# A change to a kernel

A Trainium2 kernel in Tile. Each change is traced through the code before it is run; then its result is given, and at the end why.

## The inputs

From the reference program:

~~~python
kernel_name = 'mk_hybrid_d2_jaxref_r8_a6b881'
~~~

The reference program's inputs, by name, type and shape:

~~~text
L0_attn_a_x: float32 [2, 1024, 128]
L0_attn_a_Wq: float32 [128, 128]
L0_attn_a_bq: float32 [128]
L0_attn_a_Wk: float32 [128, 128]
L0_attn_a_bk: float32 [128]
L0_attn_a_Wv: float32 [128, 128]
L0_attn_a_bv: float32 [128]
L0_attn_a_Wo: float32 [128, 128]
L0_attn_a_bo: float32 [128]
L0_attn_b_wqk: float32 [128, 128]
L0_attn_b_wov: float32 [128, 128]
L0_ffn_gate_w: float32 [8, 128]
L0_ffn_w1: float32 [8, 128, 128]
L0_ffn_b1: float32 [8, 128]
L0_ffn_w2: float32 [8, 128, 128]
L0_ffn_b2: float32 [8, 128]
L0_ffn_w3: float32 [8, 128, 128]
L0_ffn_b3: float32 [8, 128]
L0_ffn_sw1: float32 [256, 128]
L0_ffn_sw2: float32 [256, 128]
L0_ffn_sw3: float32 [128, 256]
L1_attn_a_Wq: float32 [128, 128]
L1_attn_a_bq: float32 [128]
L1_attn_a_Wk: float32 [128, 128]
L1_attn_a_bk: float32 [128]
L1_attn_a_Wv: float32 [128, 128]
L1_attn_a_bv: float32 [128]
L1_attn_a_Wo: float32 [128, 128]
L1_attn_a_bo: float32 [128]
L1_attn_a_pos_emb: float32 [1, 8, 125]
L1_attn_b_qA: float32 [4, 4, 4]
L1_attn_b_qS: float32 [4, 32, 32]
L1_attn_b_qb: float32 [128]
L1_attn_b_kA: float32 [4, 4, 4]
L1_attn_b_kS: float32 [4, 32, 32]
L1_attn_b_kb: float32 [128]
L1_attn_b_vA: float32 [4, 4, 4]
L1_attn_b_vS: float32 [4, 32, 32]
L1_attn_b_vb: float32 [128]
L1_attn_b_oA: float32 [4, 4, 4]
L1_attn_b_oS: float32 [4, 32, 32]
L1_attn_b_ob: float32 [128]
L1_attn_b_g1: float32 [128]
L1_attn_b_b1: float32 [128]
L1_attn_b_g2: float32 [128]
L1_attn_b_b2: float32 [128]
L1_ffn_Wqkv: float32 [6, 128, 3072]
L1_ffn_q_scale: float32 [6, 64]
L1_ffn_k_scale: float32 [6, 64]
L1_ffn_Wo: float32 [6, 1024, 128]
L1_ffn_ln_g: float32 [6, 128]
L1_ffn_ln_b: float32 [6, 128]
L1_ffn_W1: float32 [6, 128, 682]
L1_ffn_b1: float32 [6, 682]
L1_ffn_W2: float32 [6, 341, 128]
L1_ffn_b2: float32 [6, 128]
~~~

## The kernel

This version passes the check below. Parts that the changes do not touch are left out, as marked.

~~~python
import math
from contextlib import ExitStack
import numpy as np
import concourse.bass as bass
import concourse.tile as tile
from concourse import mybir
from concourse.bass import ds, ts
F32 = mybir.dt.float32
BF16 = mybir.dt.bfloat16
AF = mybir.ActivationFunctionType
ALU = mybir.AluOpType
AX = mybir.AxisListType
PSUM = bass.MemoryType.PSUM
P = 128
B, N, D = 2, 1024, 128
T = B * N
NBLK = T // 512
EPS = 1e-5
NEG = -1e30
HEADS, DH, WIN = 16, 8, 64
E = 8
DEPTH, LH, LD, LW = 6, 16, 64, 32
INNER = LH * LD
DI = int(D * 4 * 2 / 3)
QK_SCALE = 8.0
GT = 256
HALO = 32
XW = HALO + N + 4
EARLY = ("attn_a0", "ffn0", "attn_b0", "ffn0", "attn_a1")
LATE = ("ffn1", "attn_b1", "ffn1")
class Net:
    def __init__(self, ctx, tc, t):
        self.tc, self.nc, self.t = tc, tc.nc, t
        self.cpool = ctx.enter_context(tc.tile_pool(name="const", bufs=1))
        self.small = ctx.enter_context(tc.tile_pool(name="small", bufs=4))
        self.lnp = ctx.enter_context(tc.tile_pool(name="lnp", bufs=2))
        self.xt = [self.cpool.tile([P, 512], F32, tag=f"xt{i}", name=f"xt{i}") for i in range(NBLK)]
        self.ident = self.load("ident", [P, P])
        self.eps = self.cpool.tile([P, 1], F32, tag="eps", name="eps")
        self.nc.gpsimd.memset(self.eps, EPS)
    def load(self, name, shape, pool=None, src=None, eng=None, tag=None):
        pool = pool or self.cpool
        w = pool.tile(shape, F32, tag=tag or name, name=f"{name}_sb")
        (eng or self.nc.sync).dma_start(w, self.t[name] if src is None else src)
        return w
    def load_rows(self, name, n, pool):
        return self.load(name, [P, n], pool, self.t[name].partition_broadcast(P))
    def load_early(self, pool):
        t = self.t
        def get(name):
            return self.load(name, list(t[name].shape), pool)
        self.w = {n: get(n) for n in ("a0", "a0_mask", "f0", "f0_sel", "b0", "b0_mask", "a1")}
        self.w["a0_bv"] = self.load_rows("a0_bv", D, pool)
        self.w["a1_rows"] = self.load_rows("a1_rows", 3 * D, pool)
    def read_x(self):
        nc = self.nc
        with self.tc.tile_pool(name="rx", bufs=2) as sb, self.tc.tile_pool(
            name="rxp", bufs=2, space=PSUM
        ) as ps:
            for b in range(NBLK):
                xn = sb.tile([P, 4, P], F32, tag="xn", name=f"xin{b}")
                nc.sync.dma_start(xn, self.t["x"][ts(b, 512), :].rearrange("(c p) d -> p c d", p=P))
                tp = ps.tile([P, 4, P], F32, tag="tp", name=f"xinp{b}")
                for c in range(4):
                    nc.tensor.transpose(tp[:, c, :], xn[:, c, :], self.ident)
                nc.scalar.copy(self.xt[b], tp.rearrange("p c d -> p (c d)"))
    def write_x(self):
        nc = self.nc
        with self.tc.tile_pool(name="wx", bufs=2) as sb, self.tc.tile_pool(
            name="wxp", bufs=2, space=PSUM
        ) as ps:
            for b in range(NBLK):
                tp = ps.tile([P, 4, P], F32, tag="tp", name=f"xoutp{b}")
                for c in range(4):
                    nc.tensor.transpose(tp[:, c, :], self.xt[b][:, ts(c, P)], self.ident)
                xn = sb.tile([P, 4, P], F32, tag="xn", name=f"xout{b}")
                nc.vector.tensor_copy(xn, tp)
                nc.sync.dma_start(self.t["out"][ts(b, 512), :].rearrange("(c p) d -> p c d", p=P), xn)
    def norm(self, src, dst, ps, key, gain=None, bias=None):
        nc = self.nc
        tp = ps.tile([P, 4, P], F32, tag="tp", name=f"ln_in_{key}")
        for c in range(4):
            nc.tensor.transpose(tp[:, c, :], src[:, ts(c, P)], self.ident)
        st = self.small.tile([P, 4, 6], F32, tag="ln_st", name=f"ln_st_{key}")
        mv = self.small.tile([P, 4, 2], F32, tag="ln_mv", name=f"ln_mv_{key}")
# ... lines 86 to 88 left out
        rs = self.small.tile([P, 4], F32, tag="ln_rs", name=f"ln_rs_{key}")
        nc.scalar.activation(rs, mv[:, :, 1], AF.Sqrt, bias=self.eps)
        nc.vector.reciprocal(rs, rs)
        xn = self.lnp.tile([P, 4, P], F32, tag="ln_xn", name=f"ln_xn_{key}")
# ... lines 93 to 96 left out
        tq = ps.tile([P, 4, P], F32, tag="tp", name=f"ln_out_{key}")
        for c in range(4):
            nc.tensor.transpose(tq[:, c, :], xn[:, c, :], self.ident)
        flat = tq.rearrange("p c d -> p (c d)")
        if gain is None:
            nc.scalar.copy(dst, flat)
        else:
            nc.scalar.activation(dst, flat, AF.Identity, bias=bias, scale=gain)
    def to_psum(self, ps, tag, src, name, n=4):
        tp = ps.tile([P, 4, P], F32, tag=tag, name=name)
        for c in range(n):
            self.nc.tensor.transpose(tp[:, c, :], src(c), self.ident)
        return tp
    def attn_a0(self, key):
        nc, tc = self.nc, self.tc
        scale = 1.0 / math.sqrt(DH)
        with ExitStack() as ctx:
            wp = ctx.enter_context(tc.tile_pool(name="a0w", bufs=1))
            sb = ctx.enter_context(tc.tile_pool(name="a0s", bufs=2))
            ps = ctx.enter_context(tc.tile_pool(name="a0ps", bufs=2, space=PSUM))
            w, bv, mask = self.w["a0"], self.w["a0_bv"], self.w["a0_mask"]
            wqk = w[:, 0:1024].rearrange("p (s g e) -> p s g e", s=2, g=4)
            wv, wo = w[:, 1024:1152], w[:, 1152:1280]
            bqk = w[:, 1280:1288].rearrange("p (s g) -> p s g", s=2)
            bo = w[:, 1288:1289]
            def blk(b, k):
                return slice(WIN + 512 * k, WIN + 512 * (k + 1))
            xn, qT, kT, v = [], [], [], []
            for b in range(B):
                xn.append(wp.tile([P, WIN + N], F32, tag=f"xn{b}", name=f"a0xn{b}"))
                qT.append(wp.tile([P, 4, N], F32, tag=f"q{b}", name=f"a0q{b}"))
                kT.append(wp.tile([P, 4, WIN + N], F32, tag=f"k{b}", name=f"a0k{b}"))
                v.append(wp.tile([P, N // WIN, D], F32, tag=f"v{b}", name=f"a0v{b}"))
                nc.gpsimd.memset(xn[b][:, 0:WIN], 0.0)
                nc.gpsimd.memset(kT[b][:, :, 0:WIN], 0.0)
            for b in range(B):
                for k in range(2):
                    self.norm(self.xt[2 * b + k], xn[b][:, blk(b, k)], ps, f"{key}_{b}_{k}")
                    for g in range(4):
                        pq = ps.tile([P, 512], F32, tag="sc", name=f"a0pq{b}{k}{g}", bufs=4)
                        nc.tensor.matmul(pq, wqk[:, 0, g, :], xn[b][:, blk(b, k)], start=True, stop=True)
                        nc.scalar.activation(
                            qT[b][:, g, ts(k, 512)], pq, AF.Identity, bias=bqk[:, 0, g : g + 1]
                        )
                        pk = ps.tile([P, 512], F32, tag="sc", name=f"a0pk{b}{k}{g}", bufs=4)
                        nc.tensor.matmul(pk, wqk[:, 1, g, :], xn[b][:, blk(b, k)], start=True, stop=True)
                        nc.vector.tensor_scalar(
                            kT[b][:, g, blk(b, k)], pk, bqk[:, 1, g : g + 1], None, ALU.add
                        )
                    for c4 in range(2 * k, 2 * k + 2):
                        pv = ps.tile([P, 4, D], F32, tag="sc", name=f"a0pv{b}{c4}", bufs=4)
                        for c in range(4):
                            nc.tensor.matmul(
                                pv[:, c, :], xn[b][:, ds(WIN * (4 * c4 + c), 2 * WIN)], wv,
                                start=True, stop=True,
                            )
                        nc.vector.tensor_tensor(
                            v[b][:, ts(c4, 4), :], pv, bv[:, None, :].to_broadcast([P, 4, D]), ALU.add
                        )
            for b in range(B):
                for k in range(2):
                    oT = sb.tile([P, 512], F32, tag="oT", name=f"a0oT{b}{k}")
                    for a in range(4 * k, 4 * k + 4):
                        self.chunk_attention(b, a, qT[b], kT[b], v[b], oT[:, ts(a - 4 * k, P)], mask, scale, sb, ps)
                    y = ps.tile([P, 512], F32, tag="y", name=f"a0y{b}{k}", bufs=1)
                    nc.tensor.matmul(y, wo, oT, start=True, stop=True)
                    x = self.xt[2 * b + k]
                    nc.vector.scalar_tensor_tensor(x, y, bo, x, ALU.add, ALU.add)
    def chunk_attention(self, b, a, qT, kT, v, oT, mask, scale, sb, ps):
        nc = self.nc
        pr = sb.tile([P, 16, P], F32, tag="pr", name=f"a0pr{b}{a}")
        mx = self.small.tile([P, 16], F32, tag="mx16", name=f"a0mx{b}{a}")
        for j in range(4):
            sc = ps.tile([P, 4, P], F32, tag="sc", name=f"a0sc{b}{a}{j}", bufs=4)
            rows = slice(32 * j, 32 * j + DH)
            for c in range(2):
                t0 = P * a + WIN * c
                for g in range(4):
                    nc.tensor.matmul(
                        sc[ts(c, WIN), g, :], qT[rows, g, ds(t0, WIN)], kT[rows, g, ds(t0, 2 * WIN)],
                        start=True, stop=True,
                    )
            s, m = pr[:, ts(j, 4), :], mx[:, ts(j, 4)]
            src = sc
            if a == 0:
                nc.vector.tensor_tensor(s, sc, mask[:, None, :].to_broadcast([P, 4, P]), ALU.add)
                src = s
            nc.vector.tensor_reduce(m, src, AX.X, ALU.max)
            nc.vector.tensor_tensor(s, src, m[:, :, None].to_broadcast([P, 4, P]), ALU.subtract)
        nc.scalar.activation(pr, pr, AF.Exp, scale=scale)
        sm = self.small.tile([P, 16], F32, tag="sm16", name=f"a0sm{b}{a}")
        nc.vector.tensor_reduce(sm, pr, AX.X, ALU.add)
        nc.vector.reciprocal(sm, sm)
        nc.gpsimd.tensor_tensor(pr, pr, sm[:, :, None].to_broadcast([P, 16, P]), ALU.mult)
        av = ps.tile([P, D], F32, tag="av", name=f"a0av{b}{a}", bufs=1)
        for j in range(4):
            tp = self.to_psum(ps, "tp", lambda g: pr[:, 4 * j + g, :], f"a0tp{b}{a}{j}")
            pT = sb.tile([P, 4, P], F32, tag="pT", name=f"a0pT{b}{a}{j}", bufs=4)
            nc.scalar.copy(pT, tp)
            for g in range(4):
                cols = ts(4 * g + j, DH)
                for c in range(2):
                    nc.tensor.matmul(
                        av[ts(c, WIN), cols], pT[:, g, ts(c, WIN)], v[:, 2 * a + c, cols],
                        start=True, stop=True,
                    )
        o = sb.tile([P, D], F32, tag="o", name=f"a0o{b}{a}")
        nc.vector.tensor_copy(o, av)
        tp = ps.tile([P, 4, P], F32, tag="tp", name=f"a0to{b}{a}")
        nc.tensor.transpose(tp[:, 0, :], o, self.ident)
        nc.scalar.copy(oT, tp[:, 0, :])
    def ffn0(self, key):
        nc, tc = self.nc, self.tc
        NT = T // P
        with ExitStack() as ctx:
            cp = ctx.enter_context(tc.tile_pool(name=f"f0c_{key}", bufs=1))
            sb = ctx.enter_context(tc.tile_pool(name=f"f0s_{key}", bufs=3))
            ps = ctx.enter_context(tc.tile_pool(name=f"f0ps_{key}", bufs=2, space=PSUM))
            w, wsel = self.w["f0"], self.w["f0_sel"]
            w123 = w[:, 0 : 3 * E * P].rearrange("p (s e h) -> p s e h", s=3, e=E)
            o = 3 * E * P
            sw1, sw2, sw3 = (w[:, ds(o + 256 * i, 256)] for i in range(3))
            gate = w[:, ds(o + 768, E)]
            b1, b2 = w[:, ds(o + 776, E)], w[:, ds(o + 784, E)]
            desc = w[:, ds(o + 792, E)]
            spread, b3 = wsel[:, 0], wsel[:, 1]
            xn = []
            lg = ps.tile([P, NT, E], F32, tag="m", name=f"lg_{key}", bufs=4)
            for k in range(NBLK):
                x = cp.tile([P, 512], F32, tag=f"xn{k}", name=f"f0xn_{key}_{k}")
                self.norm(self.xt[k], x, ps, f"{key}_{k}")
                for c in range(4):
                    nc.tensor.matmul(lg[:, 4 * k + c, :], x[:, ts(c, P)], gate, start=True, stop=True)
                xn.append(x)
            def tl(name, shape=(P, NT, E)):
                return cp.tile(list(shape), F32, tag=name, name=f"{name}_{key}")
            def over_e(v):
                return v[:, :, None].to_broadcast([P, NT, E])
            s, m, sel = tl("s"), tl("m", (P, NT)), tl("sel", (P, NT, 2 * E))
            nc.vector.tensor_reduce(m, lg, AX.X, ALU.max)
# ... lines 237 to 241 left out
            one, two, cand, rest = tl("one"), tl("two"), tl("cand"), tl("rest")
            dbc = desc[:, None, :].to_broadcast([P, NT, E])
            for left, hot in ((s, one), (rest, two)):
                nc.vector.tensor_reduce(m, left, AX.X, ALU.max)
# ... lines 246 to 253 left out
            for k in range(NBLK):
                tp = ps.tile([P, 4, P], F32, tag="tp", name=f"f0ts_{key}_{k}")
                for c in range(4):
                    nc.tensor.matmul(
                        tp[0 : 2 * E, c, :], sel[:, 4 * k + c, :], self.ident, start=True, stop=True
                    )
                sT = sb.tile([2 * E, 512], F32, tag="sT", name=f"f0sT_{key}_{k}", bufs=2)
                nc.scalar.copy(sT, tp[0 : 2 * E].rearrange("p c t -> p (c t)"))
                yz = ps.tile([P, 512], F32, tag="yz", name=f"f0yz_{key}_{k}")
                def mm(name, *pairs):
                    out = ps.tile([P, 512], F32, tag="m", name=f"f0{name}_{key}_{k}", bufs=4)
                    for n, (l, r) in enumerate(pairs):
                        nc.tensor.matmul(out, l, r, start=(n == 0), stop=(n == len(pairs) - 1))
                    return out
                for c in range(2):
                    p1 = mm(f"s1{c}", (sw1[:, ts(c, P)], xn[k]))
                    p2 = mm(f"s2{c}", (sw2[:, ts(c, P)], xn[k]))
                    g = sb.tile([P, 512], F32, tag="h", name=f"f0g_{key}_{k}_{c}")
# ... lines 272 to 274 left out
                for e in range(E):
                    pb = mm(f"b{e}", (spread[:, e, :], sT))
                    xe = sb.tile([P, 512], F32, tag="xe", name=f"f0x_{key}_{k}_{e}")
                    nc.vector.tensor_tensor(xe, pb, xn[k], ALU.mult)
                    ph = mm(f"h{e}", (w123[:, 0, e, :], xe))
                    h = sb.tile([P, 512], F32, tag="h", name=f"f0h_{key}_{k}_{e}")
                    nc.scalar.activation(h, ph, AF.Silu, bias=b1[:, e : e + 1])
                    p3 = mm(f"x3{e}", (w123[:, 2, e, :], xe), (b3[:, e, :], sT))
                    x3 = sb.tile([P, 512], F32, tag="x3", name=f"f0x3_{key}_{k}_{e}")
                    nc.scalar.copy(x3, p3)
                    p2 = mm(f"x2{e}", (w123[:, 1, e, :], h))
                    nc.vector.scalar_tensor_tensor(x3, p2, b2[:, e : e + 1], x3, ALU.add, ALU.mult)
                    nc.tensor.matmul(yz, self.ident, x3, start=False, stop=(e == E - 1))
                nc.vector.tensor_tensor(self.xt[k], yz, self.xt[k], ALU.add)
    def attn_b0(self, key):
        nc, tc = self.nc, self.tc
        with ExitStack() as ctx:
            cp = ctx.enter_context(tc.tile_pool(name="b0c", bufs=1))
            sb = ctx.enter_context(tc.tile_pool(name="b0s", bufs=2))
            ps = ctx.enter_context(tc.tile_pool(name="b0ps", bufs=2, space=PSUM))
            wqk, wov = self.w["b0"][:, 0:D], self.w["b0"][:, D : 2 * D]
            causal = self.w["b0_mask"]
            xn = [cp.tile([P, N], F32, tag=f"xn{b}", name=f"b0xn{b}") for b in range(B)]
            qT = [cp.tile([P, N], F32, tag=f"q{b}", name=f"b0q{b}") for b in range(B)]
            xw = [cp.tile([P, N // P, D], F32, tag=f"xw{b}", name=f"b0xw{b}") for b in range(B)]
            for b in range(B):
                for k in range(2):
                    x = xn[b][:, ts(k, 512)]
                    self.norm(self.xt[2 * b + k], x, ps, f"{key}_{b}_{k}")
                    pq = ps.tile([P, 512], F32, tag="tp", name=f"b0pq{b}{k}")
                    nc.tensor.matmul(pq, wqk, x, start=True, stop=True)
                    nc.scalar.copy(qT[b][:, ts(k, 512)], pq)
                    pw = ps.tile([P, 4, D], F32, tag="tp", name=f"b0pw{b}{k}")
                    for c in range(4):
                        nc.tensor.matmul(pw[:, c, :], x[:, ts(c, P)], wov, start=True, stop=True)
                    nc.vector.tensor_copy(xw[b][:, ts(k, 4), :], pw)
            for b in range(B):
                for i in range(N // P):
                    n = P * (i + 1)
                    sc = ps.tile([P, N], F32, tag="sc", name=f"b0sc{b}{i}")
                    for c in range(0, n, 512):
                        m = min(512, n - c)
                        nc.tensor.matmul(
                            sc[:, ds(c, m)], qT[b][:, ts(i, P)], xn[b][:, ds(c, m)], start=True, stop=True
                        )
                    nc.vector.tensor_tensor(sc[:, ts(i, P)], sc[:, ts(i, P)], causal, ALU.add)
                    mx = self.small.tile([P, 1], F32, tag="bmx", name=f"b0mx{b}{i}")
                    nc.vector.tensor_reduce(mx, sc[:, 0:n], AX.X, ALU.max, negate=True)
                    pr = sb.tile([P, N], F32, tag="pr", name=f"b0pr{b}{i}")
                    sm = self.small.tile([P, 1], F32, tag="bsm", name=f"b0sm{b}{i}")
                    nc.scalar.activation(pr[:, 0:n], sc[:, 0:n], AF.Exp, bias=mx, accum_out=sm)
                    nc.vector.reciprocal(sm, sm)
                    y = ps.tile([P, D], F32, tag="y", name=f"b0y{b}{i}", bufs=1)
                    for c in range(0, i + 1, 4):
                        m = min(4, i + 1 - c)
                        tp = self.to_psum(ps, "tp", lambda j: pr[:, ts(c + j, P)], f"b0tp{b}{i}{c}", m)
                        pT = sb.tile([P, 4, P], F32, tag="pT", name=f"b0pT{b}{i}{c}", bufs=3)
                        nc.vector.tensor_copy(pT[:, 0:m, :], tp[:, 0:m, :])
                        for j in range(m):
                            nc.tensor.matmul(
                                y, pT[:, j, :], xw[b][:, c + j, :], start=(c + j == 0), stop=(c + j == i)
                            )
                    o = sb.tile([P, D], F32, tag="o", name=f"b0o{b}{i}")
                    nc.vector.tensor_scalar(o, y, sm, None, ALU.mult)
                    tp = ps.tile([P, 4, P], F32, tag="tp", name=f"b0to{b}{i}")
                    nc.tensor.transpose(tp[:, 0, :], o, self.ident)
                    x = self.xt[2 * b + i // 4][:, ts(i % 4, P)]
                    nc.vector.tensor_tensor(x, tp[:, 0, :], x, ALU.add)
    def pair_dots(self, sb, qkv, key):
        nc = self.nc
        dots = sb.tile([P, 2, 2, P], F32, tag="dots", name=f"dots_{key}", bufs=1)
        for s in range(2):
            for t in range(2):
                pd = sb.tile([P, 8, P], F32, tag="pd", name=f"pd_{key}_{s}{t}")
                nc.gpsimd.tensor_tensor(
                    pd, qkv[:, ts(s, 8), 0:D], qkv[:, ts(t, 8), D : 2 * D], ALU.mult
                )
                nc.vector.tensor_reduce(
                    dots[:, s, t, :], pd.rearrange("p c (h d) -> p (c h) d", d=DH), AX.X, ALU.add
                )
        return dots
    def pair_mix(self, sb, qkv, weight, key):
        nc = self.nc
        out = sb.tile([P, 16, D], F32, tag="mix", name=f"mix_{key}", bufs=1)
        def split(x):
            return x.rearrange("p c (h d) -> p c h d", d=DH)
        for s in range(2):
            part = sb.tile([P, 8, D], F32, tag="pd", name=f"part_{key}_{s}")
            dst = out[:, ts(s, 8), :]
            for t, (eng, to) in enumerate(((nc.vector, dst), (nc.gpsimd, part))):
                wt = weight(s, t).rearrange("p (c h) -> p c h", h=HEADS)
                eng.tensor_tensor(
                    split(to), split(qkv[:, ts(t, 8), 2 * D : 3 * D]),
                    wt[:, :, :, None].to_broadcast([P, 8, HEADS, DH]), ALU.mult,
                )
            nc.vector.tensor_tensor(dst, dst, part, ALU.add)
        return out
    def attn_a1(self, key):
        nc, tc = self.nc, self.tc
        scale = 1.0 / DH**0.5
        with ExitStack() as ctx:
            cp = ctx.enter_context(tc.tile_pool(name="a1c", bufs=1))
            sb = ctx.enter_context(tc.tile_pool(name="a1s", bufs=2))
            ps = ctx.enter_context(tc.tile_pool(name="a1ps", bufs=2, space=PSUM))
            w, rows = self.w["a1"], self.w["a1_rows"]
            wqkv, wo, bq, bo = w[:, 0:384], w[:, 384:512], w[:, 512:513], w[:, 513:514]
            emb, heads = w[:, 514:517], w[:, 517:533]
            pe = cp.tile([P, 3, HEADS], F32, tag="pe", name="a1pe")
            nc.gpsimd.tensor_tensor(
                pe, emb[:, :, None].to_broadcast([P, 3, HEADS]),
                heads[:, None, :].to_broadcast([P, 3, HEADS]), ALU.mult,
            )
            qkv = cp.tile([P, 16, 3 * D], F32, tag="qkv", name="a1qkv")
            li = cp.tile([P, 3, 16, HEADS], F32, tag="li", name="a1li")
            for k in range(NBLK):
                x = sb.tile([P, 512], F32, tag="xn", name=f"a1xn{k}")
                self.norm(self.xt[k], x, ps, f"{key}_{k}")
                pq = ps.tile([P, 512], F32, tag="pj", name=f"a1pq{k}", bufs=3)
                nc.tensor.matmul(pq, wqkv[:, 0:D], x, start=True, stop=True)
                qT = sb.tile([P, 512], F32, tag="qT", name=f"a1qT{k}")
                nc.scalar.activation(qT, pq, AF.Identity, bias=bq)
                pl = ps.tile([P, 4, 3, HEADS], F32, tag="pj", name=f"a1pl{k}", bufs=3)
                for c in range(4):
                    nc.tensor.matmul(pl[:, c], qT[:, ts(c, P)], pe, start=True, stop=True)
                nc.scalar.copy(li[:, :, ts(k, 4), :], pl.rearrange("p c n h -> p n c h"))
                for c in range(4):
                    pj = ps.tile([P, 3 * D], F32, tag="pj", name=f"a1pj{k}{c}", bufs=3)
# ... lines 402 to 404 left out
            def tl(name, n=2):
                return cp.tile([P, n, P], F32, tag=name, name=f"a1{name}")
            gate = cp.tile([P, 2, 2, P], F32, tag="gate", name="a1gate")
# ... lines 408 to 424 left out
            pr = cp.tile([P, 2, 2, P], F32, tag="pr", name="a1pr")
# ... lines 426 to 428 left out
            for k in range(NBLK):
                tp = self.to_psum(ps, "tp", lambda c: mix[:, 4 * k + c, :], f"a1to{k}")
                oT = sb.tile([P, 512], F32, tag="qT", name=f"a1oT{k}")
                nc.scalar.copy(oT, tp.rearrange("p c t -> p (c t)"))
                y = ps.tile([P, 512], F32, tag="pj", name=f"a1y{k}", bufs=3)
                nc.tensor.matmul(y, wo, oT, start=True, stop=True)
                nc.vector.scalar_tensor_tensor(self.xt[k], y, bo, self.xt[k], ALU.add, ALU.add)
    def attn_b1(self, key):
# ... lines 437 to 440 left out
        with ExitStack() as ctx:
            cp = ctx.enter_context(tc.tile_pool(name="b1c", bufs=1))
            sb = ctx.enter_context(tc.tile_pool(name="b1s", bufs=2))
            ps = ctx.enter_context(tc.tile_pool(name="b1ps", bufs=2, space=PSUM))
# ... lines 445 to 448 left out
            w = cp.tile([P, 4, 4, 32], F32, tag="w", name="b1w")
            for n in range(4):
                to = w if n == 0 else sb.tile([P, 4, 4, 32], F32, tag="wn", name=f"b1w{n}")
# ... lines 452 to 459 left out
            qkv = cp.tile([P, 16, 3 * D], F32, tag="qkv", name="b1qkv")
            for k in range(NBLK):
                x = sb.tile([P, 512], F32, tag="xn", name=f"b1xn{k}")
                self.norm(self.xt[k], x, ps, f"{key}_{k}")
                xq = cp.tile([P, 512], F32, tag=f"qn{k}", name=f"b1qn{k}")
                self.norm(x, xq, ps, f"{key}_{k}q", col[:, 0:1], col[:, 1:2])
                qn.append(xq)
                for c in range(4):
                    pj = ps.tile([P, 3 * D], F32, tag="pj", name=f"b1pj{k}{c}", bufs=3)
# ... lines 469 to 480 left out
            z = cp.tile([P, 2, P], F32, tag="z", name="b1z")
# ... lines 482 to 487 left out
            for k in range(NBLK):
                tp = self.to_psum(ps, "tp", lambda c: mix[:, 4 * k + c, :], f"b1to{k}")
                nc.vector.tensor_tensor(qn[k], tp.rearrange("p c t -> p (c t)"), qn[k], ALU.add)
                o = sb.tile([P, 512], F32, tag="xn", name=f"b1o{k}")
                self.norm(qn[k], o, ps, f"{key}_{k}o", col[:, 2:3], col[:, 3:4])
                y = ps.tile([P, 512], F32, tag="pj", name=f"b1y{k}", bufs=3)
# ... lines 494 to 496 left out
    def ffn1(self, key):
        nc, tc, t = self.nc, self.tc, self.t
        with ExitStack() as ctx:
            def pool(name, bufs, **kw):
                return ctx.enter_context(tc.tile_pool(name=f"{name}_{key}", bufs=bufs, **kw))
# ... lines 502 to 511 left out
            wide = cp.tile([P, 2, 512], BF16, tag="wide", name=f"wide_{key}")
# ... lines 513 to 516 left out
            identb = cp.tile([P, P], BF16, tag="identb", name=f"identb_{key}")
            nc.vector.tensor_copy(identb, self.ident)
            def new_x(b, name):
                x = xp.tile([P, XW], F32, tag=f"x{b}", name=f"x_{key}_{b}_{name}")
                nc.gpsimd.memset(x[:, 0 : HALO + 1], 0.0)
                return x
            xs = [new_x(b, "in") for b in range(B)]
            for b in range(B):
                for k in range(2):
                    src = hp.tile([P, 512], F32, tag="fxn", name=f"xn_{key}_{b}_{k}")
                    self.norm(self.xt[2 * b + k], src, ps, f"{key}_{b}_{k}")
                    nc.vector.tensor_copy(xs[b][0:64, ds(HALO + 512 * k, 512)], src[0:64, :])
                    nc.vector.tensor_copy(xs[b][64:128, ds(HALO + 1 + 512 * k, 512)], src[64:128, :])
            def add_to(dst, src, y, t0, n, bias=None):
                for lo, col in ((0, HALO + t0), (64, HALO + 1 + t0)):
                    rows = slice(lo, lo + 64)
                    if bias is None:
                        nc.vector.tensor_tensor(
                            dst[rows, ds(col, n)], y[rows, :], src[rows, ds(col, n)], ALU.add
                        )
                    else:
                        nc.vector.scalar_tensor_tensor(
                            dst[rows, ds(col, n)], y[rows, :], bias[rows, :],
                            src[rows, ds(col, n)], ALU.add, ALU.add,
                        )
            for i in range(DEPTH):
                wqkv = wp.tile([P, 3 * INNER], F32, tag="wqkv", name=f"wqkv_{key}_{i}")
                for c in range(3):
                    nc.sync.dma_start(wqkv[:, ts(c, INNER)], t["Wqkv"][i, :, ts(c, INNER)])
                wo = wp.tile([P, 8, D], F32, tag="wo", name=f"wo_{key}_{i}", bufs=1)
                nc.sync.dma_start(wo, t["Wo"][i].rearrange("(c p) e -> p c e", p=P))
                w1 = wp.tile([P, 2 * DI], F32, tag="w1", name=f"w1_{key}_{i}", bufs=1)
                nc.sync.dma_start(w1, t["W1"][i])
                w2 = wp.tile([P, 3, D], F32, tag="w2", name=f"w2_{key}_{i}", bufs=1)
                nc.sync.dma_start(w2[:, 0:2, :], t["W2"][i, 0:256, :].rearrange("(c p) e -> p c e", p=P))
                nc.sync.dma_start(w2[0 : DI - 256, 2, :], t["W2"][i, 256:DI, :])
                rows = wp.tile([P, 4 * LD], F32, tag="qks", name=f"qks_{key}_{i}", bufs=1)
                nc.sync.dma_start(rows, t["qk_scale"][i : i + 1, :].partition_broadcast(P))
                rot = wp.tile([P, 8, 4 * LD], F32, tag="rot", name=f"rot_{key}_{i}", bufs=1)
# ... lines 556 to 582 left out
    def local_attention(self, key, x0, x1, g, last, wqkv, wo, rot, band, qp, sp, ps, add_to):
        nc = self.nc
        NT = GT // P
        base = GT * g
        identb, wide = band
        kT = qp.tile([P, 8, HALO + GT], F32, tag="kT", name=f"kT_{key}")
        qT = [
            qp.tile([P, 8, P], F32, tag="qT", name=f"qT_{key}_{a}", bufs=3) for a in range(NT)
# ... lines 591 to 596 left out
        ss = self.small.tile([P, NT, 32], F32, tag="ss", name=f"ss_{key}")
        raws = []
        for a in range(NT):
            raw = qp.tile([P, 2 * INNER], F32, tag="raw", name=f"raw_{key}_{a}")
            for c in range(4):
                if c % 2 == 0:
                    sq = qp.tile([P, INNER], F32, tag="t2", name=f"sq_{key}_{a}_{c}")
                pj = ps.tile([P, 512], F32, tag="pj", name=f"pj_{key}_{a}_{c}")
# ... lines 605 to 614 left out
        rn = self.small.tile([P, NT, 32], F32, tag="rn", name=f"rn_{key}")
# ... lines 616 to 619 left out
        for a in range(NT):
            v = qp.tile([P, 2, 512], F32, tag="v", name=f"v_{key}_{a}")
            for r in range(2):
                pj = ps.tile([P, 512], F32, tag="pj", name=f"pv_{key}_{a}_{r}")
# ... lines 624 to 626 left out
                )
                nc.scalar.copy(v[:, r, :], pj)
            w = qp.tile([P, 4, 512], F32, tag="vw", name=f"vw_{key}_{a}")
            for r in range(2):
                for c in range(4):
                    nc.sync.dma_start(w[ds(64 * r + 32, 32), c, :], v[ts(c, 32), r, :])
                    if c:
                        nc.sync.dma_start(w[ds(64 * r, 32), c, :], v[ts(c - 1, 32), r, :])
                    elif last_v is None:
                        nc.gpsimd.memset(w[ds(64 * r, 32), c, :], 0.0)
                    else:
                        nc.sync.dma_start(w[ds(64 * r, 32), c, :], last_v[96:128, r, :])
            last_v = v
            vw.append(w)
        for a in range(NT):
            raw = raws[a]
            for s in range(2):
                r3 = raw[:, ts(s, INNER)].rearrange("p (h d) -> p h d", d=LD)
                nc.vector.tensor_tensor(
                    r3, r3, rn[:, a, ts(s, LH), None].to_broadcast([P, LH, LD]), ALU.mult
                )
                tabs = rot[:, NT * g + a, :].rearrange("p (k s d) -> p k s d", k=2, d=LD)[:, :, s, :]
                def tb(k, lo, n):
                    return tabs[:, k, None, lo : lo + n].to_broadcast([P, LH, n])
                t1 = qp.tile([P, INNER], F32, tag="t1", name=f"t1_{key}_{a}_{s}")
                t2 = qp.tile([P, INNER], F32, tag="t2", name=f"t2_{key}_{a}_{s}")
                t2v = t2.rearrange("p (h d) -> p h d", d=LD)
                nc.gpsimd.tensor_tensor(
                    t1.rearrange("p (h d) -> p h d", d=LD), r3, tb(0, 0, LD), ALU.mult
                )
# ... lines 657 to 660 left out
                for c in range(2):
                    tp = ps.tile([P, 4, P], F32, tag="tp", name=f"tqk_{key}_{a}_{s}_{c}")
                    for j in range(4):
                        nc.tensor.transpose(tp[:, j, :], t1[:, ts(4 * c + j, P)], self.ident)
                    if s == 0:
                        nc.scalar.copy(qT[a][:, 4 * c : 4 * c + 4, :], tp)
                    else:
                        nc.scalar.copy(kT[:, 4 * c : 4 * c + 4, ds(HALO + P * a, P)], tp)
        outT = qp.tile([P, 8, GT], F32, tag="outT", name=f"outT_{key}", bufs=1)
        for a in range(NT):
            pr = sp.tile([P, 2, 8, 64], F32, tag="pr", name=f"pr_{key}_{a}", bufs=2)
            mx = self.small.tile([P, 2, 8], F32, tag="mx", name=f"mx_{key}_{a}")
            sc = [
                ps.tile([P, 8, 64], F32, tag="sc", name=f"sc_{key}_{a}_{j}") for j in range(2)
            ]
            for j in range(2):
                nc.tensor.matmul(
                    sc[j].rearrange("p h k -> p (h k)"), identb,
                    wide[:, 1 if (g == 0 and a == 0) else 0, :], start=True, stop=False,
                )
            for hp in range(8):
                for c in range(4):
                    for j in range(2):
                        rows = slice(64 * j, 64 * j + 64)
                        nc.tensor.matmul(
                            sc[j][ts(c, 32), hp, :],
                            qT[a][rows, hp, ts(c, 32)],
                            kT[rows, hp, ds(P * a + 32 * c, 64)],
                            start=False, stop=(hp == 7),
                        )
            for j in range(2):
                nc.vector.tensor_reduce(mx[:, j], sc[j], AX.X, ALU.max)
                nc.vector.tensor_tensor(
                    pr[:, j], sc[j], mx[:, j, :, None].to_broadcast([P, 8, 64]), ALU.subtract
                )
            p3 = pr.rearrange("p j h k -> p (j h) k")
            nc.scalar.activation(p3, p3, AF.Exp, scale=QK_SCALE)
            sm = self.small.tile([P, 16], F32, tag="sm", name=f"sm_{key}_{a}")
            nc.vector.tensor_reduce(sm, p3, AX.X, ALU.add)
            nc.vector.reciprocal(sm, sm)
            nc.vector.tensor_tensor(p3, p3, sm[:, :, None].to_broadcast([P, 16, 64]), ALU.mult)
            pT = []
            for j in range(2):
                tp = ps.tile([P, 4, P], F32, tag="tp", name=f"tpr_{key}_{a}_{j}")
                for m in range(4):
                    nc.tensor.transpose(
                        tp[:, m, :], pr[:, j, 2 * m : 2 * m + 2, :].rearrange("p r k -> p (r k)"), self.ident
                    )
                pt = sp.tile([P, 4, P], F32, tag="pT", name=f"pT_{key}_{a}_{j}", bufs=4)
                nc.scalar.copy(pt, tp)
                pT.append(pt)
            av = [
                ps.tile([P, 4, P], F32, tag="av", name=f"av_{key}_{a}_{r}") for r in range(2)
            ]
            for m in range(4):
                for c in range(4):
                    for r in range(2):
                        for j in range(2):
                            rows = slice(64 * r, 64 * r + 64)
                            nc.tensor.matmul(
                                av[r][64 * j : 64 * j + 64, m, ts(c, 32)],
                                vw[a][rows, c, ts(2 * m + j, LD)],
                                pT[j][rows, m, ts(c, 32)],
                                start=True, stop=True,
                            )
            out = outT.rearrange("p (m r) t -> p r m t", r=2)
            for r in range(2):
                nc.scalar.copy(out[:, r, :, ts(a, P)], av[r])
        y = ps.tile([P, 512], F32, tag="av", name=f"y_{key}")
        for c in range(8):
            nc.tensor.matmul(y[:, 0:GT], wo[:, c, :], outT[:, c, :], start=(c == 0), stop=(c == 7))
        add_to(x1, x0, y[:, 0:GT], base, GT)
        return kT, last_v
    def gated_ffn(self, key, x1, x2, k, w1, w2, col, hp, ps, add_to):
        nc = self.nc
        xn = hp.tile([P, 512], F32, tag="fxn", name=f"fxn_{key}")
        self.norm(x1[:, ds(HALO + 512 * k, 512)], xn, ps, f"f{key}", col[:, 6:7], col[:, 7:8])
        h = hp.tile([P, 3, 512], F32, tag="fh", name=f"fh_{key}", bufs=1)
        sizes = (P, P, DI - 2 * P)
        for c, n in enumerate(sizes):
            pa = ps.tile([P, 512], F32, tag="pj", name=f"fa_{key}_{c}")
            pg = ps.tile([P, 512], F32, tag="pj", name=f"fg_{key}_{c}")
            nc.tensor.matmul(pg[0:n], w1[:, ds(DI + P * c, n)], xn, start=True, stop=True)
            nc.tensor.matmul(pa[0:n], w1[:, ds(P * c, n)], xn, start=True, stop=True)
            gl = hp.tile([P, 512], F32, tag="fgl", name=f"fgl_{key}_{c}", bufs=1)
            nc.scalar.activation(gl[0:n], pg[0:n], AF.Gelu, bias=col[0:n, 3 + c : 4 + c])
# ... lines 747 to 749 left out
        y = ps.tile([P, 512], F32, tag="av", name=f"fy_{key}")
# ... lines 751 to 753 left out
def network(tc, t):
    with ExitStack() as ctx:
        net = Net(ctx, tc, t)
        net.read_x()
        with tc.tile_pool(name="early", bufs=1) as pool:
            net.load_early(pool)
            for n, name in enumerate(EARLY):
                getattr(net, name)(f"e{n}")
        for n, name in enumerate(LATE):
            getattr(net, name)(f"l{n}")
        net.write_x()
def _rotary():
# ... lines 766 to 772 left out
    power = (pos - f(N // 2)) / f(LW // 2)
    scale = np.power(base[None, :], power[:, None])
    scale = np.concatenate([scale, scale], -1)
    cos, sin = np.cos(freqs), np.sin(freqs)
    sin[:, : LD // 2] *= -1
    inv = f(1.0) / scale
    tab = np.stack([cos * scale, cos * inv, sin * scale, sin * inv], 1).reshape(N // P, P, 4 * LD)
    return np.ascontiguousarray(tab.transpose(1, 0, 2)).astype(f)
def _band():
    q, k = np.arange(P)[:, None] % 32, np.arange(64)[None, :]
    ok = (k <= q + LW) & (k >= q)
    m = np.zeros((P, 2, 64), np.float32)
    m[:, 0] = np.where(ok, 0.0, NEG)
    m[:, 1] = m[:, 0]
    m[0:32, 1] = np.where(ok & (k >= LW), 0.0, NEG)[0:32]
    return m
def _constants():
    return {
        "ident": np.eye(P, dtype=np.float32),
        "rotary": _rotary(),
        "band": _band(),
        "a0_mask": np.where(
            (np.arange(P)[:, None] < WIN) & (np.arange(P)[None, :] < WIN), NEG, 0.0
        ).astype(np.float32),
        "b0_mask": np.where(np.arange(P)[None, :] > np.arange(P)[:, None], NEG, 0.0).astype(np.float32),
    }
def _columns(v, width=P):
    v = np.asarray(v)
    out = np.zeros((-(-v.size // width) * width,), v.dtype)
    out[: v.size] = v
    return out.reshape(-1, width).T
def _layout(a):
    f = np.float32
    t = {"x": a["L0_attn_a_x"].reshape(T, D)}
    def spread(v):
        out = np.zeros((4, 4, 32) + v.shape[1:], f)
        out[:, :, :DH] = v.reshape((4, 4, DH) + v.shape[1:])
        return out.reshape((4, P) + v.shape[1:])
    n = "L0_attn_a_"
    wqk = [spread(a[n + w]).transpose(2, 0, 1).reshape(P, 512) for w in ("Wq", "Wk")]
    t["a0"] = np.concatenate(
        wqk + [a[n + "Wv"].T, a[n + "Wo"].T]
        + [spread(a[n + v]).T for v in ("bq", "bk")] + [_columns(a[n + "bo"])],
        1,
    )
    t["a0_bv"] = a[n + "bv"].reshape(1, D)
    n = "L0_ffn_"
    w123 = [a[n + w].transpose(2, 0, 1).reshape(D, E * P) for w in ("w1", "w2", "w3")]
    sw3 = a[n + "sw3"].T.reshape(2, P, D).transpose(1, 0, 2).reshape(P, 2 * D)
    desc = np.tile(np.arange(E, 0, -1, dtype=f), (P, 1))
    t["f0"] = np.concatenate(
# ... lines 824 to 832 left out
    n = "L1_attn_a_"
    heads = np.repeat(np.eye(HEADS, dtype=f), DH, axis=0)
    t["a1"] = np.concatenate(
        [a[n + w] for w in ("Wq", "Wk", "Wv", "Wo")]
        + [_columns(a[n + "bq"]), _columns(a[n + "bo"])]
        + [np.tile(a[n + "pos_emb"][0, :, 0:3], (HEADS, 1)), heads],
        1,
    )
    t["a1_rows"] = np.concatenate([a[n + v] for v in ("bq", "bk", "bv")]).reshape(1, 3 * D)
    n = "L1_attn_b_"
    t["b1_a"] = np.stack([np.repeat(a[n + m + "A"].transpose(1, 0, 2), 32, axis=0) for m in "qkvo"], 1)
    t["b1_s"] = np.stack([np.tile(a[n + m + "S"].transpose(1, 0, 2), (4, 1, 1)) for m in "qkvo"], 1)
    t["b1_rows"] = np.concatenate([a[n + v] for v in ("qb", "kb", "vb")]).reshape(1, 3 * D)
    t["b1_cols"] = np.concatenate([_columns(a[n + v]) for v in ("g1", "b1", "g2", "b2", "ob")], 1)
    for n in ("Wo", "W1", "W2"):
        t[n] = a[f"L1_ffn_{n}"]
    w = a["L1_ffn_Wqkv"]
    wv = w[:, :, 2 * INNER :].reshape(DEPTH, D, LH // 4, 2, 2 * LD).transpose(0, 1, 3, 2, 4)
    t["Wqkv"] = np.concatenate([w[:, :, : 2 * INNER], wv.reshape(DEPTH, D, INNER)], 2)
    qs, ks = a["L1_ffn_q_scale"], a["L1_ffn_k_scale"]
    roll = lambda v: np.roll(v, LD // 2, axis=-1)
# ... lines 854 to 869 left out
def kernel(**inputs):
# ... lines 871 to 875 left out
    t = {
        k: nc.dram_tensor(f"in_{k}", v.shape, mybir.dt.from_np(v.dtype), kind="ExternalInput").ap()
        for k, v in arrays.items()
    }
    t["out"] = nc.dram_tensor("out", (T, D), F32, kind="ExternalOutput").ap()
    with tile.TileContext(nc) as tc:
        network(tc, t)
    r = run_bass_kernel_spmd(nc, [{f"in_{k}": v for k, v in arrays.items()}], core_ids=[0])
    return r.results[0]["out"].reshape(B, N, D)
~~~

## The check

Each version is built for the chip and then run in the instruction-level simulator with its race detector on. The run must end, and the outputs must be finite and agree with the reference within bounds. A version can fail by a data race, a semaphore race, a deadlock, NaN or inf, wrong values, a read of memory that it has not written, or a refusal by the build. The simulator fills memory that was never written with NaN and refuses most reads of bytes that still belong to an earlier tile. Tile gives a tile its slot at its first write; tiles of one tag take their slots in the order in which the code first writes them, while other ready work may be reordered; a deadlock over slots is found when the kernel is built.

## Change 1, to the kernel above

~~~diff
--- before.py
+++ after.py
@@ -116,9 +116,10 @@
             ps = ctx.enter_context(tc.tile_pool(name="a0ps", bufs=2, space=PSUM))
             w, bv, mask = self.w["a0"], self.w["a0_bv"], self.w["a0_mask"]
             wqk = w[:, 0:1024].rearrange("p (s g e) -> p s g e", s=2, g=4)
-            wv, wo = w[:, 1024:1152], w[:, 1152:1280]
-            bqk = w[:, 1280:1288].rearrange("p (s g) -> p s g", s=2)
-            bo = w[:, 1288:1289]
+            wv = w[:, 1024:1152]
+            wo = w[:, 1152:1664].rearrange("p (g e) -> p g e", g=4)
+            bqk = w[:, 1664:1672].rearrange("p (s g) -> p s g", s=2)
+            bo = w[:, 1672:1673]
             def blk(b, k):
                 return slice(WIN + 512 * k, WIN + 512 * (k + 1))
             xn, qT, kT, v = [], [], [], []
@@ -126,7 +127,8 @@
                 xn.append(wp.tile([P, WIN + N], F32, tag=f"xn{b}", name=f"a0xn{b}"))
                 qT.append(wp.tile([P, 4, N], F32, tag=f"q{b}", name=f"a0q{b}"))
                 kT.append(wp.tile([P, 4, WIN + N], F32, tag=f"k{b}", name=f"a0k{b}"))
-                v.append(wp.tile([P, N // WIN, D], F32, tag=f"v{b}", name=f"a0v{b}"))
+                v.append(wp.tile([P, N // WIN, HEADS, 32], F32, tag="v", name=f"a0v{b}"))
+                nc.gpsimd.memset(v[b], 0.0)
                 nc.gpsimd.memset(xn[b][:, 0:WIN], 0.0)
                 nc.gpsimd.memset(kT[b][:, :, 0:WIN], 0.0)
             for b in range(B):
@@ -150,36 +152,41 @@
                                 pv[:, c, :], xn[b][:, ds(WIN * (4 * c4 + c), 2 * WIN)], wv,
                                 start=True, stop=True,
                             )
-                        nc.vector.tensor_tensor(
-                            v[b][:, ts(c4, 4), :], pv, bv[:, None, :].to_broadcast([P, 4, D]), ALU.add
-                        )
+                        for c in range(4):
+                            nc.vector.tensor_tensor(
+                                v[b][:, 4 * c4 + c, :, 0:DH],
+                                pv[:, c, :].rearrange("p (h d) -> p h d", d=DH),
+                                bv.rearrange("p (h d) -> p h d", d=DH), ALU.add,
+                            )
             for b in range(B):
                 for k in range(2):
-                    oT = sb.tile([P, 512], F32, tag="oT", name=f"a0oT{b}{k}")
+                    oT = sb.tile([P, 4, 512], F32, tag="oT", name=f"a0oT{b}{k}")
                     for a in range(4 * k, 4 * k + 4):
-                        self.chunk_attention(b, a, qT[b], kT[b], v[b], oT[:, ts(a - 4 * k, P)], mask, scale, sb, ps)
+                        self.chunk_attention(b, a, qT[b], kT[b], v[b], oT[:, :, ts(a - 4 * k, P)], mask, scale, sb, ps)
                     y = ps.tile([P, 512], F32, tag="y", name=f"a0y{b}{k}", bufs=1)
-                    nc.tensor.matmul(y, wo, oT, start=True, stop=True)
+                    for g in range(4):
+                        nc.tensor.matmul(y, wo[:, g, :], oT[:, g, :], start=(g == 0), stop=(g == 3))
                     x = self.xt[2 * b + k]
                     nc.vector.scalar_tensor_tensor(x, y, bo, x, ALU.add, ALU.add)
     def chunk_attention(self, b, a, qT, kT, v, oT, mask, scale, sb, ps):
         nc = self.nc
         pr = sb.tile([P, 16, P], F32, tag="pr", name=f"a0pr{b}{a}")
         mx = self.small.tile([P, 16], F32, tag="mx16", name=f"a0mx{b}{a}")
-        for j in range(4):
-            sc = ps.tile([P, 4, P], F32, tag="sc", name=f"a0sc{b}{a}{j}", bufs=4)
-            rows = slice(32 * j, 32 * j + DH)
+        scs = [ps.tile([P, 4, P], F32, tag="sc", name=f"a0sc{b}{a}{j}", bufs=4) for j in range(4)]
+        for g in range(4):
             for c in range(2):
                 t0 = P * a + WIN * c
-                for g in range(4):
+                for j in range(4):
+                    rows = slice(32 * j, 32 * j + DH)
                     nc.tensor.matmul(
-                        sc[ts(c, WIN), g, :], qT[rows, g, ds(t0, WIN)], kT[rows, g, ds(t0, 2 * WIN)],
+                        scs[j][ts(c, WIN), g, :], qT[rows, g, ds(t0, WIN)], kT[rows, g, ds(t0, 2 * WIN)],
                         start=True, stop=True,
                     )
+        for j in range(4):
             s, m = pr[:, ts(j, 4), :], mx[:, ts(j, 4)]
-            src = sc
+            src = scs[j]
             if a == 0:
-                nc.vector.tensor_tensor(s, sc, mask[:, None, :].to_broadcast([P, 4, P]), ALU.add)
+                nc.vector.tensor_tensor(s, src, mask[:, None, :].to_broadcast([P, 4, P]), ALU.add)
                 src = s
             nc.vector.tensor_reduce(m, src, AX.X, ALU.max)
             nc.vector.tensor_tensor(s, src, m[:, :, None].to_broadcast([P, 4, P]), ALU.subtract)
@@ -188,23 +195,21 @@
         nc.vector.tensor_reduce(sm, pr, AX.X, ALU.add)
         nc.vector.reciprocal(sm, sm)
         nc.gpsimd.tensor_tensor(pr, pr, sm[:, :, None].to_broadcast([P, 16, P]), ALU.mult)
-        av = ps.tile([P, D], F32, tag="av", name=f"a0av{b}{a}", bufs=1)
+        pT = []
         for j in range(4):
             tp = self.to_psum(ps, "tp", lambda g: pr[:, 4 * j + g, :], f"a0tp{b}{a}{j}")
-            pT = sb.tile([P, 4, P], F32, tag="pT", name=f"a0pT{b}{a}{j}", bufs=4)
-            nc.scalar.copy(pT, tp)
-            for g in range(4):
-                cols = ts(4 * g + j, DH)
-                for c in range(2):
+            t = sb.tile([P, 4, P], F32, tag="pT", name=f"a0pT{b}{a}{j}", bufs=6)
+            nc.scalar.copy(t, tp)
+            pT.append(t)
+        av = ps.tile([P, 4, P], F32, tag="av", name=f"a0av{b}{a}", bufs=1)
+        for g in range(4):
+            for c in range(2):
+                for j in range(4):
                     nc.tensor.matmul(
-                        av[ts(c, WIN), cols], pT[:, g, ts(c, WIN)], v[:, 2 * a + c, cols],
-                        start=True, stop=True,
+                        av[ts(j, 32), g, ts(c, WIN)], v[:, 2 * a + c, 4 * g + j, :],
+                        pT[j][:, g, ts(c, WIN)], start=True, stop=True,
                     )
-        o = sb.tile([P, D], F32, tag="o", name=f"a0o{b}{a}")
-        nc.vector.tensor_copy(o, av)
-        tp = ps.tile([P, 4, P], F32, tag="tp", name=f"a0to{b}{a}")
-        nc.tensor.transpose(tp[:, 0, :], o, self.ident)
-        nc.scalar.copy(oT, tp[:, 0, :])
+        nc.scalar.copy(oT, av)
     def ffn0(self, key):
         nc, tc = self.nc, self.tc
         NT = T // P
@@ -811,7 +816,7 @@
     n = "L0_attn_a_"
     wqk = [spread(a[n + w]).transpose(2, 0, 1).reshape(P, 512) for w in ("Wq", "Wk")]
     t["a0"] = np.concatenate(
-        wqk + [a[n + "Wv"].T, a[n + "Wo"].T]
+        wqk + [a[n + "Wv"].T, spread(a[n + "Wo"].T).transpose(1, 0, 2).reshape(P, 512)]
         + [spread(a[n + v]).T for v in ("bq", "bk")] + [_columns(a[n + "bo"])],
         1,
     )
~~~

### Trace

1. The hunks, in order.
- Weights: `wo` becomes `w[:, 1152:1664]` viewed [128, 4, 128]; `bqk` moves to 1664:1672, `bo` to 1672:1673.
- `v[b]` becomes [128, 16, 16, 32] fp32 in pool `wp` (`a0w`, `bufs=1`); its tag goes from `f"v{b}"` to `"v"`; a GpSimd `memset(v[b], 0.0)` is added.
- The bias add into `v` becomes four VectorE ops per `c4`. `oT` (pool `sb`, 2 slots) becomes [128, 4, 512]; `y` accumulates four matmuls.
- Scores: four `scs[j]` tiles of tag `sc` (4 slots) are live together, with `j` innermost.
- `pT` goes to `bufs=6`; `av` becomes [128, 4, 128] PSUM; `o` and the last transpose go, and ScalarE copies `av` to `oT`.
- `_layout`: `Wo.T` is spread to 512 columns.

2. Offsets in `a0`. The columns are 512 + 512 (`wqk`), 128 (`Wv`), 512 (`Wo`), 4 + 4 (biases), 1 (`bo`). The boundaries fall at 1024, 1152, 1664, 1672, 1673, as the new slices have them. `get` loads `list(t[name].shape)`, so the tile follows the array. `spread` puts row `32g + 8j + d` of `Wo.T` at group `g`, partition `32j + d`, which is head `4g + j`; partitions `32j + 8` to `32j + 31` are zero.

3. Slots of tag `"v"`. Both `v[0]` and `v[1]` now carry `tag="v"` in `tc.tile_pool(name="a0w", bufs=1)`, and the `tile` call passes no `bufs=`. They share one slot of 16 × 16 × 32 × 4 = 32768 bytes per partition. First writes follow code order: `memset(v[0])` takes the slot; `memset(v[1])` gets it only when `v[0]` is released, after its last reader, the `av` matmul of `chunk_attention(0, 7)` on `v[:, 15, 15, :]`. That alone is only a wait. Is anything that `chunk_attention(0, a)` needs held behind `v[1]`?

4. Order of tag `sc` (4 slots), by first write in the code. Per `(b, k)` the projection loop writes `pq`, `pk` for g = 0..3 (8 tiles), then two `pv` (2 tiles): 10 tiles.
- b=0, k=0: tiles 0 to 9; b=0, k=1: tiles 10 to 19.
- b=1, k=0: tiles 20 to 29, with `a0pv10`, `a0pv11` as 28, 29.
- b=1, k=1: tiles 30 to 39, with `a0pv12`, `a0pv13` as 38, 39.
- `chunk_attention(0, 0)`: `a0sc000` to `a0sc003` are tiles 40 to 43.
The projection loop covers both values of `b` before the attention loop starts, so all four `pv` tiles of b=1 are written before tile 40.

5. Release of the `pv` tiles. `pv` is read only by `nc.vector.tensor_tensor(v[b][:, 4 * c4 + c, :, 0:DH], pv[:, c, :]..., ...)`. For b=0 these write `v[0]`, which holds the slot, so tiles 8, 9, 18, 19 are released. For b=1 they write `v[1]`, which has no slot. Tile 28 is written by its matmuls and stays held; tile 29 likewise. Two slots remain, through which tiles 30 to 37 rotate, since their readers write `qT[1]` and `kT[1]`, which have tags of their own. Tiles 38 and 39 take those last two slots and stay held as well. All four `sc` slots now belong to `pv` tiles of b=1.

6. The cycle. Tile 40, `scs[0]` of chunk (0, 0), needs an `sc` slot. A slot comes free only when the adds into `v[1]` run. Those need `v[1]` to have the `"v"` slot. That needs `v[0]` released, which needs the `av` matmuls of chunks (0, 0) to (0, 7). Each `av` matmul reads `pT[j]`, made from `pr`, made from `scs[j]`. So tile 40 waits on itself. Could reordering of ready work avoid this? The score matmuls of chunk (0, 0) are ready by data once `qT[0]` and `kT[0]` exist, but they are first writes of tag `sc`, and those go in code order, behind tiles 28, 29, 38, 39. No order of the remaining work frees a slot. With `f"v{b}"` each batch had its slot and the `pv` tiles drained; the shared tag removes that. This is a deadlock over slots on every schedule.

7. GpSimd neighbours. `memset(v[1])` stands before `memset(xn[1][:, 0:WIN])` and `memset(kT[1]...)` in the code. These have other tags and may be scheduled ahead of it; if they were not, `a0pv10`, which reads `xn[1][:, 0:128]`, would stall earlier, with tile 28 unwritten and tile 40 still behind it. The same cycle results.

8. SBUF space, per partition. `wp`: `xn` 2 × 4352, `qT` 2 × 16384, `kT` 2 × 17408, `v` 32768, together 109056 bytes. `sb`: `oT` 2 × 8192, `pr` 2 × 8192, `pT` 6 × 2048, together 45056. That is 154112 bytes. Before, `v` took 2 × 8192, `oT` 2 × 2048, `pT` 4 × 2048, `o` 2 × 512 and `a0` 1536 bytes less, so growth is 16384 + 12288 + 4096 − 1024 + 1536 = 33280 bytes. The shapes of `f0_sel` and `b0` are set in left-out lines of `_layout`, so the full total cannot be formed.

9. PSUM banks. `tp` 2, `sc` 4, `y` 1, `av` 1: 8 banks. `av` is 4 × 128 × 4 = 2048 bytes, one bank exactly. The four live `scs` need 4 slots and have 4; the four live `pT` have 6.

10. Score matmuls. Row tile `32j` now alternates innermost, and each `j` writes its own `scs[j]`. The Trainium skill, page "PSUM — Partial Sum Buffer", forbids different row tiles on one bank at the same time; separate live tiles give separate banks. Over g = 0..3 and c = 0, 1 every element of each `scs[j]` is written.

11. The `av` product. `v[:, 2a + c, 4g + j, :]` is [128, 32] stationary, `pT[j][:, g, ts(c, WIN)]` is [128, 64] moving, and the output is partitions `32j..32j+31`, 64 columns. These are column tiles, which that page allows in one bank. All use `start=True, stop=True`, so nothing accumulates. Head `4g + j` matches `pr[:, 4j + g, :]`. Columns 8 to 31 of `v` are zeros from the memset, so the pad rows of `oT` are finite zeros against zero rows of `wo`. For a = 7, c = 1 the index is 15, inside 16. The `y` group opens with `start=(g == 0)` in its own bank.

12. Weighing. Layout, banks, indices and arithmetic hold (steps 2, 9, 10, 11). SBUF space is open: 33280 bytes of growth against a total that cannot be formed, a possible refusal only. The cycle of steps 3 to 6 between the single `"v"` slot and the four `sc` slots is certain from the printed lines and is found when the kernel is built. The forecast is a deadlock.

Verdict before the run: it deadlocks (chance of passing: 3 in 100).

### Result

The version deadlocked.

~~~text
DeadlockException: Deadlock detected!
Tile a0v1_152 (needed by I-153, InstMemset from kernel.py::131) is waiting for a slot of tag 'v' of pool 'a0w' (bufs=1); all of that tag's slots are held by a0v0_145.
Tile a0sc000_443 (needed by I-447, InstMatmult from kernel.py::181) is waiting for a slot of tag 'sc' of pool 'a0ps' (bufs=4); all of that tag's slots are held by a0pv10_351, a0pv11_360, a0pv12_422, a0pv13_431.
If the tiles on a line above must be live at the same time, raise bufs= for their tag or give some of them another tag.
  line 886, in kernel: with tile.TileContext(nc) as tc:
~~~

## Trying a fix

Steps 3 to 6 found this fault. The message shows it: `a0v1_152` waits for the one slot of tag `v`, held by `a0v0_145`, and `a0sc000_443` waits on four `sc` slots held by `a0pv10`, `a0pv11`, `a0pv12` and `a0pv13`. A repair has to give `v[1]` its own slot.

~~~diff
--- before.py
+++ after.py
@@ -128,5 +128,5 @@
                 qT.append(wp.tile([P, 4, N], F32, tag=f"q{b}", name=f"a0q{b}"))
                 kT.append(wp.tile([P, 4, WIN + N], F32, tag=f"k{b}", name=f"a0k{b}"))
-                v.append(wp.tile([P, N // WIN, HEADS, 32], F32, tag="v", name=f"a0v{b}"))
+                v.append(wp.tile([P, N // WIN, HEADS, 32], F32, tag=f"v{b}", name=f"a0v{b}"))
                 nc.gpsimd.memset(v[b], 0.0)
                 nc.gpsimd.memset(xn[b][:, 0:WIN], 0.0)
~~~

With tags `v0` and `v1` in pool `a0w`, `memset(v[1])` waits for nothing, the adds read the four `pv` tiles of b=1, and the `sc` slots come free for chunk (0, 0). The new risk is space: `v` takes 65536 bytes per partition, so the two pools hold 186880 bytes beside the constants and the early weights, some of whose shapes are left out. Against about 208 KiB usable, that total may be refused. Chance of passing: 42 in 100.

The patched version was refused by the build.

~~~text
ValueError: Not enough space for pool "a0s" with 44 kb per partition, max_allocated=0 in MemoryType.SB. There was 17.15625 kb per partition left
  Pool allocated at kernel.py:115
  line 887, in kernel: network(tc, t)
  line 760, in network: with ExitStack() as ctx:
~~~

### A second try, on top of the first

The first try's cause held, but its patch fell short on space: a second slot of `v` does not fit. Pool `a0w` now takes `xn` 8704, `qT` 32768, `kT` 34816 and `v` 65536 bytes, 141824 or 138.5 KiB, which leaves 17.15625 KiB. Pool `a0s` needs `oT` 16384, `pr` 16384 and `pT` 12288 bytes, the 44 KiB of the message, so 26.84375 KiB are missing. The padding to `HEADS, 32` doubled each `v` tile to 32 KiB. One slot would leave 49.15625 KiB, but it serves both batches only if batch 0 ends its attention before batch 1 fills `v`. A repair that keeps one slot of `v` can supply that order in the code. Merging the two loops over `b`, with the `memset` of `v[b]` inside, keeps the padded tiles, `bufs=6` and the matmul order.

~~~diff
--- before.py
+++ after.py
@@ -128,9 +128,9 @@
                 qT.append(wp.tile([P, 4, N], F32, tag=f"q{b}", name=f"a0q{b}"))
                 kT.append(wp.tile([P, 4, WIN + N], F32, tag=f"k{b}", name=f"a0k{b}"))
-                v.append(wp.tile([P, N // WIN, HEADS, 32], F32, tag=f"v{b}", name=f"a0v{b}"))
-                nc.gpsimd.memset(v[b], 0.0)
                 nc.gpsimd.memset(xn[b][:, 0:WIN], 0.0)
                 nc.gpsimd.memset(kT[b][:, :, 0:WIN], 0.0)
             for b in range(B):
+                v.append(wp.tile([P, N // WIN, HEADS, 32], F32, tag="v", name=f"a0v{b}"))
+                nc.gpsimd.memset(v[b], 0.0)
                 for k in range(2):
                     self.norm(self.xt[2 * b + k], xn[b][:, blk(b, k)], ps, f"{key}_{b}_{k}")
@@ -159,5 +159,4 @@
                                 bv.rearrange("p (h d) -> p h d", d=DH), ALU.add,
                             )
-            for b in range(B):
                 for k in range(2):
                     oT = sb.tile([P, 4, 512], F32, tag="oT", name=f"a0oT{b}{k}")
~~~

Batch 0's 32 score tiles now precede batch 1's tiles in tag `sc`, so the last `av` matmul on `v[0]` waits on nothing of batch 1, and `v[1]` then takes the slot. Space is 49.15625 KiB against 44. Batch 0 updates only `xt[0]` and `xt[1]`, after both of its norms have read them; batch 1 reads `xt[2]` and `xt[3]`. What remains is a second fault in the new matmuls, which no run has reached; their shapes and banks hold as traced. Chance of passing: 88 in 100.

The patched version passed the check.

The run confirms that one `v` slot fits and serves both batches once each batch attends before the next projects; the patched version was not run on a chip. It cures the fault and gives up letting batch 1's projections go ahead of batch 0's scores. Moving only the value projections was another place.

"give `v[1]` its own slot" is false: the passing patch shares one. "doubled" is false: 8192 to 32768 bytes is fourfold.

## Why change 1 failed

The rule comes from the code, the message and the terms of the check: tiles of one tag share `bufs` slots, a slot is held until the tile's last use, and first writes of a tag go in code order. Before the change, `tag=f"v{b}"` gave each batch its own slot, so every `pv` drained although the projection loop covered both batches first.

The runs showed a second fault. Pools that are open together share the bytes of each partition, and a pool takes `bufs` slots for each of its tags. Separate tags for the padded tiles cost one more slot of 32768 bytes, and pool `a0s` no longer fits. With one slot of `v`, the tiles whose readers write the second `v` tile must not hold every slot of a tag that the uses of the first still need. Here `sc` has four slots and four such `pv` tiles, so in the code the score tiles of batch 0 have to come before the last of them.

On a chip. The build stops while the instructions are being ordered, so no program exists and nothing reaches a chip.

The trace in hindsight. The forecast was right. Steps 3 to 6 decided it, naming the shared `"v"` slot and the same four `pv` holders that the message lists. The result settles the doubt of step 7: `a0pv10` holds a slot, so its first matmul, which reads `xn[1][:, 0:128]`, was not stuck behind the blocked memset. The space doubt of step 8 is settled too: the patched version keeps the single padded slot and builds, while a second one was refused. The padded `v` product of step 11 ran in the patched version, and its values passed.

To carry over. When a change merges per-batch tags into one tag with fewer slots than tiles, find the last reader of the first tile and check whether the producers of the second tile hold every slot of another tag that this reader's chain needs, taking first writes in code order. Before splitting the tag again, add the extra slot to the space total; if it does not fit, keep the second tile's producers from holding all the slots that the first tile's uses need, for example by writing those uses first in the code.
